# Second-layer sparse attention: edge and self weights moved into a PSUM bank, with hidden transposes narrowed to one bank

A Trainium2 kernel in raw Bass, reviewed for correctness before it was run.

## The reference

~~~python
import numpy as np
import jax
import jax.numpy as jnp
def _softmax(x, axis=-1):
    return jax.nn.softmax(x, axis=axis)
def _gelu(x):
    return jax.nn.gelu(x, approximate=True)
def _silu(x):
    return jax.nn.silu(x)
def _sigmoid(x):
    return jax.nn.sigmoid(x)
def _layernorm(x, axis=-1, eps=1e-05):
    m = jnp.mean(x, axis=axis, keepdims=True)
    v = jnp.var(x, axis=axis, keepdims=True)
    return (x - m) / jnp.sqrt(v + eps)
def _scatter_add(tgt, idx, src, axis=0):
    return tgt.at[idx].add(src)
def _segment_sum(src, seg, n):
    return jax.ops.segment_sum(src, seg, n)
kernel_name = 'mk_adj_resnorm_d2_adj_r2_380c8d'
def setup_inputs(seed: int=0):
    np.random.seed(seed)
    _w = jnp.asarray
    def _rec_inputs():
        import jax
        import jax.numpy as jnp
        _gk = jax.random.key(seed)
        x = -0.0004776 + 1.001 * jax.random.normal(jax.random.fold_in(_gk, 1), (2048, 512), jnp.float32)
        _a = jax.random.bernoulli(jax.random.fold_in(_gk, 2), 0.00195312, (2048, 2048))
        _a = jnp.logical_or(_a, jnp.eye(2048, dtype=bool))
        _af = _a.astype(jnp.float32)
        adj = _af
        return (x, adj)
    x, adj = _rec_inputs()
    def _L0_gnn_setup():
        import jax, jax.numpy as jnp
        import numpy as np
        N, H, E, HEADS = (1500, 512, 10000, 8)
        DK = H // HEADS
        key = jax.random.key(seed)
        k1, k2, k3, k4 = jax.random.split(key, 4)
        inst_feature = jax.random.normal(k1, (N, H), dtype=jnp.float32)
        rel_pair_index = jax.random.randint(k2, (E, 2), 0, N, dtype=jnp.int64)
        agg = jnp.zeros((N, N), dtype=jnp.float32)
        agg = agg.at[rel_pair_index[:, 0], rel_pair_index[:, 1]].set(1.0)
        agg = agg.at[jnp.arange(N), jnp.arange(N)].set(1.0)
        std = float(np.sqrt(2.0 / (H + DK)))
        Wq = jax.random.normal(k3, (H, H), dtype=jnp.float32) * std
        Wk = jax.random.normal(k4, (H, H), dtype=jnp.float32) * std
        bq = jnp.zeros((H,), dtype=jnp.float32)
        bk = jnp.zeros((H,), dtype=jnp.float32)
        return {'inst_feature': inst_feature, 'aggregator_matrix': agg, 'rel_pair_index': rel_pair_index, 'Wq': Wq, 'bq': bq, 'Wk': Wk, 'bk': bk}
    _L0_gnn_all = _L0_gnn_setup()
    _L0_gnn_in = {k: v for k, v in _L0_gnn_all.items() if k in ('rel_pair_index', 'Wq', 'bq', 'Wk', 'bk')}
    del _L0_gnn_all
    def _L1_gnn_setup():
        import jax, jax.numpy as jnp
        import numpy as np
        N = 2048
        D_IN = 512
        H = 16
        DH = D_IN // H
        ALPHA = 0.2
        MASK_VAL = -65500.0
        key = jax.random.key(seed)
        ks = jax.random.split(key, 7)
        x = jax.random.normal(ks[0], (N, D_IN), dtype=jnp.float32)
        adj = jax.random.randint(ks[1], (N, N), 0, 2).astype(jnp.float32)
        s = 1.0 / np.sqrt(D_IN)
        W_seq = jax.random.normal(ks[2], (D_IN, D_IN), dtype=jnp.float32) * s
        a1 = jax.random.normal(ks[3], (DH,), dtype=jnp.float32) / np.sqrt(DH)
        a2 = jax.random.normal(ks[4], (DH,), dtype=jnp.float32) / np.sqrt(DH)
        W_out = jax.random.normal(ks[5], (D_IN, D_IN), dtype=jnp.float32) * s
        b_out = jax.random.normal(ks[6], (D_IN,), dtype=jnp.float32) * 0.01
        return {'x': x, 'adj': adj, 'W_seq': W_seq, 'a1': a1, 'a2': a2, 'W_out': W_out, 'b_out': b_out}
    _L1_gnn_all = _L1_gnn_setup()
    _L1_gnn_in = {k: v for k, v in _L1_gnn_all.items() if k in ('W_seq', 'a1', 'a2', 'W_out', 'b_out')}
    del _L1_gnn_all
    return {'x': x, 'adj': adj, 'L0_gnn_rel_pair_index': _L0_gnn_in['rel_pair_index'], 'L0_gnn_Wq': _L0_gnn_in['Wq'], 'L0_gnn_bq': _L0_gnn_in['bq'], 'L0_gnn_Wk': _L0_gnn_in['Wk'], 'L0_gnn_bk': _L0_gnn_in['bk'], 'L1_gnn_W_seq': _L1_gnn_in['W_seq'], 'L1_gnn_a1': _L1_gnn_in['a1'], 'L1_gnn_a2': _L1_gnn_in['a2'], 'L1_gnn_W_out': _L1_gnn_in['W_out'], 'L1_gnn_b_out': _L1_gnn_in['b_out']}
def reference(x, adj, L0_gnn_rel_pair_index, L0_gnn_Wq, L0_gnn_bq, L0_gnn_Wk, L0_gnn_bk, L1_gnn_W_seq, L1_gnn_a1, L1_gnn_a2, L1_gnn_W_out, L1_gnn_b_out):
    import jax
    import jax.numpy as jnp
    def _L0_gnn_ref(inst_feature, aggregator_matrix, rel_pair_index, Wq, bq, Wk, bk):
        import jax, jax.numpy as jnp
        import numpy as np
        N, H, E, HEADS = (1500, 512, 10000, 8)
        DK = H // HEADS
        n = inst_feature.shape[0]
        sub = rel_pair_index[:, 0]
        obj = rel_pair_index[:, 1]
        q = (inst_feature[sub] @ Wq.T + bq).reshape(-1, HEADS, DK)
        k = (inst_feature[obj] @ Wk.T + bk).reshape(-1, HEADS, DK)
        att = ((q * k).sum(-1) / np.sqrt(DK)).T.astype(inst_feature.dtype)
        scores = jnp.zeros((HEADS, n, n), dtype=inst_feature.dtype)
        scores = scores.at[:, sub, obj].set(att)
        mask = (1.0 - aggregator_matrix).astype(bool)
        scores = jnp.where(mask[None], -jnp.inf, scores)
        di = jnp.arange(n)
        scores = scores.at[:, di, di].set(1e-07)
        attn = jax.nn.softmax(scores, axis=2)
        aggregator_factor = attn.sum(axis=0) / HEADS
        return aggregator_factor @ inst_feature
    def _L1_gnn_ref(x, adj, W_seq, a1, a2, W_out, b_out):
        import jax, jax.numpy as jnp
        import numpy as np
        N = 2048
        D_IN = 512
        H = 16
        DH = D_IN // H
        ALPHA = 0.2
        MASK_VAL = -65500.0
        seq = (x @ W_seq).reshape(N, H, DH)
        score1 = jnp.einsum('nhd,d->hn', seq, a1)
        score2 = jnp.einsum('nhd,d->hn', seq, a2)
        scores = score1[:, :, None] + score2[:, None, :]
        scores = jax.nn.leaky_relu(scores, negative_slope=ALPHA)
        scores = scores + (1.0 - adj)[None, :, :] * MASK_VAL
        attn = jax.nn.softmax(scores, axis=-1)
        hidden = jnp.einsum('hij,jhd->ihd', attn, seq).reshape(N, D_IN)
        hidden = hidden @ W_out + b_out
        return jax.nn.elu(hidden)
    x = _layernorm(x + _L0_gnn_ref(x, adj, L0_gnn_rel_pair_index, L0_gnn_Wq, L0_gnn_bq, L0_gnn_Wk, L0_gnn_bk), axis=-1)
    x = _layernorm(x + _L1_gnn_ref(x, adj, L1_gnn_W_seq, L1_gnn_a1, L1_gnn_a2, L1_gnn_W_out, L1_gnn_b_out), axis=-1)
    return x
_drawn_inputs = setup_inputs
def setup_inputs(seed=0):
    import zlib
    import numpy as np
    out = dict(_drawn_inputs(seed))
    spreads = {'L0_gnn_bq': (0.0, 2.0), 'L0_gnn_bk': (0.0, 2.0)}
    factors = {'L0_gnn_Wq': 54.134, 'L0_gnn_Wk': 74.306, 'L1_gnn_b_out': 7.141}
    for name, (base, spread) in spreads.items():
        noise = np.random.default_rng([zlib.crc32(name.encode()), seed]).standard_normal(out[name].shape)
        drawn = base * np.exp(spread * noise) if base else spread * noise
        out[name] = jnp.asarray(drawn.astype(out[name].dtype))
    for name, factor in factors.items():
        out[name] = (out[name] * factor).astype(out[name].dtype)
    return out
~~~

## The kernel before

This version passed the check below.

Parts that the change does not touch are left out, as marked.

~~~python
from contextlib import ExitStack
import numpy as np
import concourse.bass as bass
from concourse import mybir
ALU = mybir.AluOpType
ACT = mybir.ActivationFunctionType
X = mybir.AxisListType.X
F32 = mybir.dt.float32
F16 = mybir.dt.float16
BF16 = mybir.dt.bfloat16
I32 = mybir.dt.int32
P = 128
class Stage:
    def __init__(self, sem, steps):
        self.sem, self.n, self.at = sem, len(steps), {s: i for i, s in enumerate(steps)}
    def after(self, turn, step):
        return turn * self.n + (self.at[step] + 1)
def two_layer_graph_attention(nc, x, adj, pairs, Wq, bq, Wk, bk, W_seq, a1, a2, W_out, b_out, out):
    N, D = x.shape
    E = pairs.shape[0]
    NB = N // P
    KT = D // P
    H0, H1 = 8, 16
    D0, D1 = D // H0, D // H1
    HW = D1 + 1
    ROW = H1 * HW
    HALF = ROW // 2
    SLOPE, EPS, SELF = 0.2, 1e-5, 1e-7
    LONE = float(np.exp(-SELF))
    TC = E // P
    TAIL = E - TC * P
    T = TC + 1
    CH = 8
    KE = 4
    GE = KE + 1
    GR = 3
    KW = 18 + 32
    FEW = 3
    FAR = 5.0e6
    NONE = 1.0e9
    FEWER = P // 2
    LAST = NB - 4
    SENT = 11
    AGAIN = ((0, 4), (4, 6), (6, 10), (10, 16))
    assert N * N < FAR < 2 ** 23
    with ExitStack() as ctx:
        def sb(name, shape, dt=F32):
            return ctx.enter_context(nc.sbuf_tensor(name, shape, dt))
        def sem(name):
            return ctx.enter_context(nc.semaphore(name))
# ... lines 51 to 123 left out
        ps = ctx.enter_context(nc.psum_tensor("ps", [P, 8, 512], F32))
# ... lines 125 to 128 left out
        WT = part(arenaA, 0, [2, KT, D])
# ... lines 130 to 170 left out
        owner = nc.dram_tensor("owner", (N * N, 1), F32).ap()
        mtab = nc.dram_tensor("mtab", (N, H0), F32).ap()
        wtab = nc.dram_tensor("wtab", (N, 9), F32).ap()
        seqtab = nc.dram_tensor("seqtab", (N, ROW), F32).ap()
        etab = nc.dram_tensor("etab", (2, H1, N), F32).ap()
# ... lines 176 to 212 left out
        NCH = -(-T // CH)
# ... lines 214 to 235 left out
                      + ["rd", "hid", "end"])
        L_pe = Stage(sem("L_pe"), [f"j{j}" for j in range(NB)])
        c_eb = sem("c_eb")
        cnt_made, cnt_summed, bad_made, bad_summed, flag_made = (
            sem(n) for n in ("cnt_made", "cnt_summed", "bad_made", "bad_summed", "flag_made"))
        span_made, keys_spread, keys_saved, edges_made = (
            sem(n) for n in ("span_made", "keys_spread", "keys_saved", "edges_made"))
        tab_store, e_arg, e_exp, e_mul, e_agg, e_rec, e_hid = (
            sem(n) for n in ("tab_store", "e_arg", "e_exp", "e_mul", "e_agg", "e_rec", "e_hid"))
        e_gather = [sem(f"e_gather{k}") for k in range(GR)]
        sp_arg = sem("sp_arg")
        e_first = [sem("e_first0"), sem("e_first1")]
        s1_split, mxe_made = sem("s1_split"), sem("mxe_made")
        self_arg, self_made, self_exp, self_kept = (sem(n) for n in ("self_arg", "self_made", "self_exp", "self_kept"))
        own_laid, e_own, hot_made, late_link = (sem(n) for n in ("own_laid", "e_own", "hot_made", "late_link"))
        e_link = sem("e_link")
        opened = sem("opened")
        e_cap, stat, z_sum = sem("e_cap"), sem("stat"), sem("z_sum")
        def every_tile(eng, body, count):
            with eng.Fori(0, T) as u:
                with eng.If(u * P < count):
                    body(u)
        def misfits(eng):
            eng.wait_ge(flag_made, 1)
            return eng.value_load(badi[0:1, 0:1], min_val=0, max_val=4 * P)
        def how_many(eng):
            eng.wait_ge(nv_made, 1)
            return eng.value_load(nvali[0:1, 0:1], min_val=0, max_val=T * P)
        def parts_of(b):
            return ((0, FEW), (FEW, GE)) if b == 0 else ((0, GE),)
        def lots_of(b):
            return tuple((k, k + 1) for k in range(GE)) if b == 0 else ((0, 2), (2, GE))
        def weighed(b, k):
            before_b = sum(len(lots_of(a)) for a in range(b))
            return before_b + 1 + [lo <= k < hi for lo, hi in lots_of(b)].index(True)
        def bank(n, width=512):
            return ps[:, n, 0:width]
        RB = ps[:, 5:8, :].rearrange("p a b -> p (a b)")[:, 0:10 * P].rearrange("p (r e) -> p r e", r=10)
        R0 = ps[:, 6:8, :].rearrange("p a (r e) -> p (a r) e", e=P)
        NW = 2 * KT
        def x_again(b):
            return x_soon[:, b, :] if b < 4 else x_late[:, b, :]
        def turn_banks(b):
            k = 2 * (b % 2)
            return ps[:, k:k + 2, :].rearrange("p a c -> p (a c)").bitcast(F16).rearrange("p (j i) -> p j i", j=NB)
        def last_half(c):
            return bank((7, 0)[c])[:, c * D // 2:(c + 1) * D // 2]
        def half_bank(n):
            return ps[:, (2, 3, 6)[n % 3], 0:D // 2 + H1]
        def sent(b):
            return 16 * ((b - SENT) // 2 + 1)
        rows_of = part(arenaA, 0, [NB, ROW])
        seq = part(arenaA, 0, [NB, H1, HW])
        hid = rows_of[:, :, 0:D]
        x1 = ax
        HC = D // 2 + H1
# ... lines 292 to 315 left out
        G = part(spare, 6144, [GR, GE * H1, HW])
# ... lines 317 to 321 left out
        s2 = seq[:, :, :, D1]
        gm = sb("gm", [P, 3, H1])
        M2 = sb("M2", [P, H1])
        EF = part(arenaB, 3 * N + NB * (D1 + 1), [4, NB, H1])
        Fh = part(arenaB, 7696, [2, NB])
        rden = part(arenaB, 7728, [2, 8])
        z = part(scores, NB * 2 * H1, [2, NB, H1])
        Wo = part(spare, 0, [KT, D])
        hT = part(spare, 2048, [2, KT, P])
        zt = part(spare, 3072, [2, D])
        ze = part(spare, 4096, [2, D])
        zt2 = part(spare, 5120, [2, D])
        bo_at = 6144 + GR * GE * ROW
        bo = part(spare, bo_at, [D])
        sa = part(arenaB, 2 * NB * GE * H1, [4, NB, H1])
        selfp = part(arenaB, 2 * NB * GE * H1 + 4 * NB * H1, [NB, H1])
        block = ctx.enter_context(nc.Block())
        @block.sync
        def _(sp):
            def load_row(b):
                if b >= 2:
                    sp.wait_ge(row_cast, b - 1)
                sp.dma_start(arow[:, b % 2, :], adj[b * P:(b + 1) * P, :]).then_inc(c_row[b % 2], 16)
            def load_x(q):
                sp.dma_start(x_in[:, 4 * q:4 * q + 4, :],
                             x[4 * q * P:4 * (q + 1) * P, :].rearrange("(b p) d -> p b d", p=P)).then_inc(c_x[q], 16)
            sp.wait_ge(cleared, 1)
            sp.dma_start(pr[:, 0:TC, :], pairs[0:TC * P, :].rearrange("(p t) c -> p t c", p=P)).then_inc(c_pr, 16)
            sp.dma_start(pr[0:TAIL, TC, :], pairs[TC * P:E, :]).then_inc(c_pr, 16)
            load_row(0)
            load_x(0)
# ... lines 353 to 364 left out
            sp.dma_start(Wse, W_seq.rearrange("(b p) d -> p b d", p=P)).then_inc(c_we, 16)
            sp.dma_start(a12[:, 0, :], a1.rearrange("(o d) -> o d", o=1).to_broadcast([P, D1])).then_inc(c_a12, 16)
            sp.dma_start(a12[:, 1, :], a2.rearrange("(o d) -> o d", o=1).to_broadcast([P, D1])).then_inc(c_a12, 16)
            def send_row(b):
                sp.wait_ge(row_cast, b + 1)
# ... lines 370 to 390 left out
            for q, (lo, hi) in enumerate(AGAIN[1:]):
                sp.dma_start(x_late[:, lo:hi, :],
                             x[lo * P:hi * P, :].rearrange("(b p) d -> p b d", p=P)).then_inc(again[q + 1], 16)
            count = how_many(sp)
            with sp.If(FEWER < count):
# ... lines 396 to 439 left out
        def _(pool):
            g = nc.gpsimd
            g.memset(ident[:], 0.0).then_inc(masks, 1)
            g.memset(ones[:], 1.0).then_inc(masks, 1)
            g.memset(bias[:, 0:1], SELF).then_inc(masks, 1)
# ... lines 445 to 458 left out
            pool.wait_ge(masks, 10)
            g.tensor_copy(identh[:], ident[:]).then_inc(masks, 1)
            pool.wait_ge(idx_made, 1)
            for t in range(T):
# ... lines 463 to 524 left out
            with pool.If(misfit < 1):
                pool.wait_ge(tab_store, 16 * NB)
                for b in range(NB):
                    if b % 4 == 0:
                        pool.wait_ge(edges_made, b // 4 + 1)
                    if b >= GR:
                        pool.wait_ge(e_agg, b - GR + 1)
                    for k in range(GE):
                        landed = e_first[k // FEW] if b == 0 else e_gather[b % GR]
# ... lines 534 to 538 left out
        def _(pe):
            t = nc.tensor
            pe.wait_ge(masks, 11)
            def turn_rows(b):
# ... lines 543 to 545 left out
                for j in range(NB):
                    ins = t.transpose(turn_banks(b)[:, j, :], arowh[:, b % 2, j * P:(j + 1) * P], identh[:])
                    if j % 8 == 7:
                        ins.then_inc(row_turned, 1)
            def multiply(b, lo, hi):
                if lo == 0 and b < SENT:
                    pe.wait_ge(row_evac, 2 * (b + 1))
# ... lines 553 to 597 left out
            def pair_rows():
# ... lines 599 to 604 left out
                pe.wait_ge(ue_made, 1)
                t.transpose(ps[:, 1, 0:P], Ue[:], ident[:]).then_inc(rows_made, 1)
            def pair_sums():
                pe.wait_ge(u_saved, 1)
# ... lines 609 to 623 left out
            Q = NB // 4
# ... lines 625 to 653 left out
            def loop_a(u):
                D_, M_, S_ = A_dve, A_pe, A_act
# ... lines 656 to 719 left out
                        pe.wait_ge(s12_saved, n - 2)
                    for k in range(KT):
                        ins = t.matmul(half_bank(n), xT[:, b % 2, k, :], Wx[:, k, s, :], start=(k == 0),
                                       stop=(k == KT - 1))
                    ins.then_inc(seq_made, 1)
            def spread_keys(b):
                pe.wait_ge(span_made, b + 1)
                pe.wait_ge(s1_split, b + 1)
                if b >= 1:
                    pe.wait_ge(keys_saved, b)
                for k in range(KE):
                    ins = t.matmul(ps[:, 7, k * KW:(k + 1) * KW], span[:, b % 2, k * P:(k + 1) * P], ek[:, b, :],
                                   start=True, stop=True, skip_group_check=True)
                ins.then_inc(keys_spread, 1)
            def turn_hidden(b):
                if b >= 2:
                    pe.wait_ge(h_evac, b - 1)
                for k in range(KT):
                    ins = t.transpose(bank(4 + b % 2)[:, k * P:(k + 1) * P], hid[:, b, k * P:(k + 1) * P], ident[:])
                ins.then_inc(h_turned, 1)
            def project(b):
                if b == 0:
                    pe.wait_ge(o_load, 32)
                pe.wait_ge(bias_laid, b + 1)
                pe.wait_ge(h_evac, b + 1)
                for k in range(KT):
                    ins = t.matmul(bank(6 + b % 2), hT[:, b % 2, k, :], Wo[:, k, :], start=False, stop=(k == KT - 1),
                                   skip_group_check=True)
                ins.then_inc(z_made, 1)
            def project_half(c):
                b = NB - 1
                pe.wait_ge(bias_laid, NB + c)
                pe.wait_ge(h_evac, NB)
                for k in range(KT):
                    ins = t.matmul(last_half(c), hT[:, b % 2, k, :], Wo[:, k, c * D // 2:(c + 1) * D // 2], start=False,
# ... lines 755 to 778 left out
            def pe_first_norm():
# ... lines 780 to 797 left out
                pe.wait_ge(g_part, 1)
                t.transpose(ps[0:H1, 6, 0:P], gm[:, 0, :], ident[:]).then_inc(g_turned, 1)
                pe.wait_ge(g_diag, 1)
                pe.wait_ge(keys_saved, NB)
# ... lines 802 to 805 left out
            def pe_second_layer():
                misfit = misfits(pe)
                with pe.If(misfit < 1):
                    for b in range(NB):
                        if b == 1:
                            open_bank(6)
                            open_bank(7)
                        if b >= 2:
                            pe.wait_ge(e_hid, b - 1)
                            turn_hidden(b - 2)
                        if b >= 3:
                            project(b - 3)
                        pe.wait_ge(e_own, b + 1)
                        pe.wait_ge(hot_made, b + 1)
                        for k in range(1, GE):
                            pe.wait_ge(e_mul, weighed(b, k))
                            for c in range(2):
                                ins = t.matmul(bank(2 * (b % 2) + c, HALF), ehot[:, b % 2, k - 1, :],
                                               Grow[:, b % GR, k, c * HALF:(c + 1) * HALF],
                                               start=False, stop=(k == GE - 1), skip_group_check=True)
                        ins.then_inc(e_agg, 1)
                    pe.wait_ge(e_hid, NB - 1)
                    turn_hidden(NB - 2)
                    project(NB - 3)
                    pe.wait_ge(e_hid, NB)
                    turn_hidden(NB - 1)
                    project(NB - 2)
                    for c in range(2):
                        project_half(c)
                with pe.If(0 < misfit):
                    pe_dense()
                    pe.wait_ge(L_dve.sem, L_dve.n * H1)
# ... lines 838 to 857 left out
        def _(act):
# ... lines 859 to 869 left out
            def high(b):
                s.copy(xsplit[:, 0, b, :], x_in[:, b, :]).then_inc(high_done, 1)
            def save_turned(b):
                for k in range(2):
                    act.wait_ge(row_turned, 2 * b + k + 1)
                    s.copy(adjT[:, b, 8 * k:8 * k + 8, :], turn_banks(b)[:, 8 * k:8 * k + 8, :]).then_inc(row_evac, 1)
            def save_ax(b):
                act.wait_ge(ax_made, b + 1)
                s.copy(ax[:, b, :], bank(4 + b % 2)).then_inc(ax_saved, 1)
            cast_row(0)
            for q in range(4):
# ... lines 881 to 889 left out
            def block_step(b):
                if b + 1 < NB:
                    cast_row(b + 1)
                if b == 15:
                    act.wait_ge(rows_made, 1)
                    s.copy(Up[:], ps[:, 1, 0:P]).then_inc(u_saved, 1)
                if b < SENT:
                    save_turned(b)
                save_ax(b - 2)
                if b == 3:
                    for g in range(NW):
                        act.wait_ge(w_turned, g + 1)
                        s.copy(WT[:, g // KT, g % KT, :], bank(6 + g % 2)).then_inc(w_evac_a, 1)
                if b == 13:
                    act.wait_ge(so_turned, 1)
                    for w in range(2):
                        s.copy(xsoT[:, w].rearrange("p k e -> p (k e)"), bank(6 + w)).then_inc(so_evac, 1)
            def last_rows():
                for b in (NB - 2, NB - 1):
                    block_step(b)
                act.wait_ge(pair_step.sem, pair_step.after(0, "mx8"))
                s.activation(pe8[:, 3, :], pe8[:, 2, :], ACT.Exp).then_inc(ex8_made, 1)
                s.activation(pe8[:, 4, :], pe8[:, 0, :], ACT.Exp, scale=-1.0).then_inc(ex8_made, 1)
                s.activation(pe8[:, 5, :], pe8[:, 0, :], ACT.Exp, scale=-1.0, bias=bias[:, 0:1]).then_inc(ex8_made, 1)
                s.activation(gate[:, 4:5], bias[:, 1:2], ACT.Sqrt)
                save_ax(NB - 2)
            for b in range(2, NB - 2):
                block_step(b)
            def loop_a(u):
                act.wait_ge(A_pe.sem, A_pe.after(u, "turn"))
                for w in range(2):
                    s.copy(xsoT[:, w].rearrange("p k e -> p (k e)"), bank(1 + w)).then_inc(A_act.sem, 1)
                act.wait_ge(A_pe.sem, A_pe.after(u, "qk"))
                s.copy(ksbm, bank(4)).then_inc(A_act.sem, 1)
            def loop_b(u):
                act.wait_ge(B_dve.sem, B_dve.after(u, "cap"))
                s.activation(attv[:, 1, :], attv[:, 0, :], ACT.Exp).then_inc(B_act.sem, 1)
            def act_many_pairs(count):
                save_ax(NB - 1)
# ... lines 929 to 931 left out
                act.wait_ge(mx_made, 1)
                s.activation(rt[:, 1], rt[:, 0], ACT.Exp, scale=-1.0).then_inc(e_made, 1)
                s.activation(rt[:, 2], rt[:, 0], ACT.Exp, scale=-1.0, bias=bias[:, 0:1]).then_inc(e_made, 1)
                act.wait_ge(slow_wload, 16 * (KT + 1))
            def scale_x(b):
# ... lines 937 to 941 left out
                s.activation(bank(4 + b % 2), x_again(b), ACT.Identity,
                             scale=selfw[:, 1, b:b + 1]).then_inc(scaled, 1)
            def root(b):
                act.wait_ge(var_made, b + 1)
                s.activation(rstd[:, 0, b:b + 1], mv[:, b, 1:2], ACT.Sqrt, bias=bias[:, 1:2]).then_inc(root_made, 1)
            def save_xT(b):
                act.wait_ge(x_turned, b + 1)
                if b >= 2:
                    act.wait_ge(seq_made, 2 * b - 2)
                s.copy(xT[:, b % 2].rearrange("p k e -> p (k e)"), bank(b % 2)).then_inc(x_evac, 1)
            def save_seq(b):
                for k in range(2):
                    n = 2 * b + k
                    act.wait_ge(seq_made, n + 1)
                    s.copy(seq[:, b, 8 * k:8 * k + 8, 0:D1],
                           half_bank(n)[:, 0:D // 2].rearrange("p (h d) -> p h d", h=8)).then_inc(seq_saved, 1)
                    s.copy((s1, s2)[k][:, b, :], half_bank(n)[:, D // 2:D // 2 + H1]).then_inc(s12_saved, 1)
            def save_keys(b):
                act.wait_ge(keys_spread, b + 1)
                if b == 0:
                    act.wait_ge(summed, 4)
                if b % 4 == 0 and b >= 8:
                    act.wait_ge(edges_made, b // 4 - 1)
                s.copy(kbuf[:, b % 8].rearrange("p k c -> p (k c)"), ps[:, 7, 0:KE * KW]).then_inc(keys_saved, 1)
            def copy_turned(b):
                act.wait_ge(h_turned, b + 1)
                if b >= 2:
                    act.wait_ge(z_made, b - 1)
                s.copy(hT[:, b % 2].rearrange("p k e -> p (k e)"), bank(4 + b % 2)).then_inc(h_evac, 1)
            def lay_bias(b):
                if b == 0:
                    act.wait_ge(o_load, 32)
                    act.wait_ge(opened, 6)
                if b >= 2:
                    act.wait_ge(z_sum, b - 1)
                s.copy(bank(6 + b % 2), bo).then_inc(bias_laid, 1)
            def elu_part(b, measured=0):
                act.wait_ge(z_made, b + 1)
                if b >= 2:
                    act.wait_ge(z_used, b - 1)
                if measured > 0:
                    act.wait_ge(stat, 4 * measured)
                s.activation(zt[:, b % 2, :], bank(6 + b % 2), ACT.Relu, scale=-1.0).then_inc(z_neg, 1)
                act.wait_ge(z_neg, b + 1)
                s.activation(ze[:, b % 2, :], zt[:, b % 2, :], ACT.Exp, scale=-1.0).then_inc(z_exp, 1)
            def lay_half(c):
                if c == 0:
                    act.wait_ge(z_sum, NB - 2)
                else:
                    act.wait_ge(e_hid, NB - 1)
                s.copy(last_half(c), bo[:, c * D // 2:(c + 1) * D // 2]).then_inc(bias_laid, 1)
            def elu_half(c):
                b, cols = NB - 1, slice(c * D // 2, (c + 1) * D // 2)
                act.wait_ge(z_made, NB + c)
                act.wait_ge(z_used, b - 1)
                s.activation(zt[:, b % 2, cols], last_half(c), ACT.Relu, scale=-1.0).then_inc(z_neg, 1)
                act.wait_ge(z_neg, NB + c)
                s.activation(ze[:, b % 2, cols], zt[:, b % 2, cols], ACT.Exp, scale=-1.0).then_inc(z_exp, 1)
            def spread_of(b):
                act.wait_ge(z_used, b + 1)
                s.activation(zt[:, b % 2, :], x1[:, b, :], ACT.Identity, accum_out=stats[:, b, 0:1]).then_inc(stat, 1)
                act.wait_ge(stat, 4 * b + 1)
                s.activation(mv[:, b, 0:1], stats[:, b, 0:1], ACT.Identity, scale=-1.0 / D).then_inc(stat, 1)
                s.activation(stats[:, b, 1:2], stats[:, b, 0:1], ACT.Identity, scale=-float(D) ** -1.5).then_inc(stat, 1)
                act.wait_ge(stat, 4 * b + 3)
                s.activation(zt[:, b % 2, :], x1[:, b, :], ACT.Square, bias=stats[:, b, 1:2], scale=float(D) ** -0.5,
                             accum_out=mv[:, b, 1:2]).then_inc(stat, 1)
            def last_roots(lo, hi, k):
                s.activation(rstd[:, 0, lo:hi], mv[:, lo:hi, 1], ACT.Ln, bias=bias[:, 1:2]).then_inc(log_made, 1)
                act.wait_ge(log_made, k + 1)
                s.activation(rstd[:, 1, lo:hi], rstd[:, 0, lo:hi], ACT.Exp, scale=-0.5).then_inc(last_root, 1)
            def norm_of(b):
                act.wait_ge(last_root, b // 2 + 1)
                s.activation(stats[:, b, 2:3], mv[:, b, 0:1], ACT.Identity, scale=rstd[:, 1, b:b + 1]).then_inc(shift_made, 1)
                act.wait_ge(shift_made, b + 1)
                s.activation(x1[:, b, :], x1[:, b, :], ACT.Identity, bias=stats[:, b, 2:3],
                             scale=rstd[:, 1, b:b + 1]).then_inc(fin_a, 1)
            def act_first_norm(last_waits):
                act.wait_ge(fast_done if last_waits else pairs_ready, 1)
# ... lines 1021 to 1041 left out
                save_seq(NB - 1)
                save_keys(NB - 2)
                save_keys(NB - 1)
            def act_second_layer():
                misfit = misfits(act)
                with act.If(misfit < 1):
                    s.preload_act_table_set("natural_log_exp_and_others")
                    act.wait_ge(self_made, 1)
                    s.activation(sa[:, 2], sa[:, 1], ACT.Exp).then_inc(self_exp, 1)
                    for b in range(NB):
                        for lo, hi in parts_of(b):
                            n = b + 1 + (b > 0 or lo > 0)
                            a0, a2 = (earg[:, i, lo * H1:hi * H1] for i in (0, 2))
                            act.wait_ge(e_arg, n)
                            if n >= 2:
                                act.wait_ge(e_exp, n - 1)
                            s.activation(a2, a0, ACT.Relu, scale=-1.0).then_inc(e_cap, 1)
                            act.wait_ge(e_cap, n)
                            s.activation(G[:, b % GR, lo * H1:hi * H1, D1], a2, ACT.Exp, scale=-1.0).then_inc(e_exp, 1)
                        if b >= 2:
                            copy_turned(b - 2)
                        if b >= 4:
                            elu_part(b - 4, b - 5)
                        if b >= 5:
                            spread_of(b - 5)
                        if b >= 2:
                            lay_bias(b - 2)
                        if b >= 6 and b % 2 == 0:
                            act.wait_ge(stat, 4 * (b - 4))
                            last_roots(b - 6, b - 4, b // 2 - 3)
                        if b >= 7:
                            norm_of(b - 7)
                    elu_part(LAST, LAST - 1)
                    spread_of(LAST - 1)
# ... lines 1076 to 1097 left out
                with act.If(0 < misfit):
                    act.wait_ge(args_made, 1)
                    for k in range(2):
                        s.activation(EF[:, k], z[:, k], ACT.Exp).then_inc(exps_made, 1)
                    act.wait_ge(args_made, 2)
                    s.activation(EF[:, 2], z[:, 0], ACT.Exp).then_inc(exps_made, 1)
                    s.activation(EF[:, 3], z[:, 0], ACT.Exp, scale=SLOPE).then_inc(exps_made, 1)
                    for k in range(2):
                        act.wait_ge(s1_turned, k + 1)
                        s.copy(eT[0:H1, k, :], ps[0:H1, 0:4, :].rearrange("p a b -> p (a b)")).then_inc(s1_saved, 1)
                    for b in range(NB):
                        lay_bias(b)
# ... lines 1110 to 1124 left out
        def _(dve):
            v = nc.vector
            links, sp_args = [0], [0]
            SEG = N // 8
# ... lines 1129 to 1204 left out
            def attend():
# ... lines 1206 to 1217 left out
                v.tensor_tensor(diag, ident[:].unsqueeze(1).to_broadcast([P, 10, P]),
                                rowsrc[:].unsqueeze(2).to_broadcast([P, 10, P]), ALU.mult).then_inc(pair_step.sem, 1)
            def weigh_pairs():
                dve.wait_ge(rows_made, 1)
# ... lines 1222 to 1246 left out
            def share_pairs():
# ... lines 1248 to 1260 left out
                v.tensor_tensor(vsel[:], lead3[:].unsqueeze(2).to_broadcast([P, 3, NB]),
                                bsel[:].unsqueeze(1).to_broadcast([P, 3, NB]), ALU.mult).then_inc(pair_step.sem, 1)
                link(v.tensor_tensor(tmp[:, 10:11], tmp[:, 8:9], curS[:, H0:H0 + 1], ALU.mult))
                link(v.tensor_tensor(tmp[:, 11:12], tmp[:, 7:8], tmp[:, 10:11], ALU.subtract))
# ... lines 1265 to 1336 left out
            def loop_a(u):
                S = A_dve
# ... lines 1339 to 1409 left out
            def loop_put(u):
                S = O1_dve
# ... lines 1412 to 1418 left out
            def loop_get(u):
                S = O2_dve
# ... lines 1421 to 1426 left out
                own("blank")
                dve.wait_ge(O2_pool.sem, O2_pool.after(u, "first"))
                dve.wait_ge(b_own, 16 * (u + 1))
                v.scalar_tensor_tensor(cur[:, 10:11], winner[:], cur[:, 11:12], cur[:, 10:11], ALU.is_equal,
# ... lines 1431 to 1435 left out
            def loop_b(u):
                S = B_dve
# ... lines 1438 to 1444 left out
                dve.wait_ge(b_m, 16 * (u + 1))
                dve.wait_ge(B_pool.sem, B_pool.after(u, "first"))
                v.tensor_scalar_max(mg[:], mg[:], SELF).then_inc(S.sem, 1)
                own("mx")
# ... lines 1449 to 1461 left out
            def loop_c(u):
                S = C_dve
# ... lines 1464 to 1470 left out
                dve.wait_ge(c_gather, 32 * (u + 1))
                dve.wait_ge(C_pool.sem, C_pool.after(u, "first"))
                v.tensor_tensor(attv[:, 0, :], curS[:, 0:H0], tg[:, 0:H0], ALU.mult).then_inc(S.sem, 1)
                own("sp")
# ... lines 1475 to 1626 left out
            link(v.tensor_reduce(gm[0:H1, 2, 0:1], ps[0:H1, 6, 0:P], X, ALU.max))
            v.tensor_scalar(gm[0:H1, 1, :], ident[0:H1, 0:H1], gm[0:H1, 2, 0:1], None, ALU.mult).then_inc(g_diag, 1)
            v.tensor_tensor(sa[:, 0], s1, s2, ALU.add).then_inc(self_arg, 1)
            dve.wait_ge(self_arg, 1)
# ... lines 1631 to 1638 left out
            def sums(b):
                k = 2 * (b % 2)
                return ps[:, k:k + 2, 0:HALF].rearrange("p c (h e) -> p c h e", h=8)
            def heads(rows):
                return rows.rearrange("p (c h) e -> p c h e", c=2)
            def own_share(b):
                dve.wait_ge(self_kept, 1)
                dve.wait_ge(opened, 4)
                if b >= 2:
                    dve.wait_ge(e_hid, b - 1)
                v.tensor_tensor(sums(b), heads(seq[:, b]),
                                heads(selfp[:, b].unsqueeze(2)).to_broadcast([P, 2, 8, HW]), ALU.mult).then_inc(own_laid, 1)
            def add_nearest(b):
                dve.wait_ge(own_laid, b + 1)
                dve.wait_ge(e_mul, weighed(b, 0))
                v.tensor_tensor(sums(b), sums(b), heads(G[:, b % GR, 0:H1]), ALU.add).then_inc(e_own, 1)
            def finish(b):
                dve.wait_ge(e_agg, b + 1)
                v.reciprocal(sden[:, b % 2].rearrange("p (c h) -> p c h", c=2), sums(b)[:, :, :, D1]).then_inc(e_rec, 1)
                dve.wait_ge(e_rec, b + 1)
                v.tensor_tensor(heads(hid[:, b, :].rearrange("p (h d) -> p h d", h=H1)), sums(b)[:, :, :, 0:D1],
                                heads(sden[:, b % 2].unsqueeze(2)).to_broadcast([P, 2, 8, D1]), ALU.mult).then_inc(e_hid, 1)
            def self_args():
                v.tensor_tensor(sa[:, 1], s1, mB, ALU.add).then_inc(self_arg, 1)
                dve.wait_ge(self_arg, 3)
                v.scalar_tensor_tensor(sa[:, 3], sa[:, 1], SLOPE, sa[:, 1], ALU.mult, ALU.max).then_inc(self_arg, 1)
                dve.wait_ge(self_arg, 4)
                v.tensor_tensor(sa[:, 0], sa[:, 2], sa[:, 3], ALU.subtract).then_inc(self_arg, 1)
                v.tensor_tensor(mxe[:, :, 0:H1], sa[:, 3], lacks[:].unsqueeze(2).to_broadcast([P, NB, H1]),
                                ALU.add).then_inc(mxe_made, 1)
                dve.wait_ge(self_arg, 5)
                v.tensor_scalar_min(sa[:, 1], sa[:, 0], 0.0).then_inc(self_made, 1)
            def largest(c):
                rows = "p b (k h) -> p b k h"
                some = mxe[:, 4 * c:4 * c + 4, H1:].rearrange(rows, k=KE)
                v.tensor_tensor(some, s1e[:, 4 * c:4 * c + 4, H1:].rearrange(rows, k=KE),
                                M2[:].unsqueeze(1).unsqueeze(1).to_broadcast([P, 4, KE, H1]), ALU.add).then_inc(mxe_made, 1)
                dve.wait_ge(mxe_made, 2 * c + 3)
                v.scalar_tensor_tensor(some, some, SLOPE, some, ALU.mult, ALU.max).then_inc(mxe_made, 1)
            def arguments(b, lo, hi):
                first, most = (w[:, b, lo * H1:hi * H1] for w in (s1e, mxe))
                a0, a1_ = (earg[:, n, lo * H1:hi * H1] for n in range(2))
                v.tensor_tensor(a0, first, G[:, b % GR, lo * H1:hi * H1, D1], ALU.add).then_inc(sp_arg, 1)
                sp_args[0] += 1
                dve.wait_ge(sp_arg, sp_args[0])
# ... lines 1684 to 1694 left out
            def sparse():
# ... lines 1696 to 1702 left out
                dve.wait_ge(seq_made, 2 * NB)
                dve.wait_ge(x_evac, NB)
                dve.wait_ge(tab_store, 16 * NB)
                late(v.memset(seq[:, :, :, D1:HW], 1.0))
                def one_hots(b):
                    v.tensor_tensor(ehot[:, b % 2], iota[:, 0:P].unsqueeze(1).to_broadcast([P, KE, P]),
                                    erow[:, b * KE:(b + 1) * KE].unsqueeze(2).to_broadcast([P, KE, P]),
                                    ALU.is_equal).then_inc(hot_made, 1)
                def weigh(b, lo, hi):
                    dve.wait_ge(e_exp, b + 1 + (b > 0 or lo > 0))
                    for first, last in lots_of(b):
                        if not lo <= first < hi:
                            continue
                        some = G[:, b % GR, first * H1:last * H1]
                        v.tensor_tensor(some[:, :, 0:D1], some[:, :, 0:D1],
                                        some[:, :, D1:HW].to_broadcast([P, (last - first) * H1, D1]),
                                        ALU.mult).then_inc(e_mul, 1)
                        if first == 0:
                            add_nearest(b)
                own_share(0)
                one_hots(0)
                for lo, hi in parts_of(0):
                    dve.wait_ge(e_first[lo // FEW], 16 * (hi - lo))
                    arguments(0, lo, hi)
                    weigh(0, lo, hi)
                for b in range(1, NB):
                    if b == 1:
                        own_share(1)
                        one_hots(1)
                    dve.wait_ge(e_gather[b % GR], 16 * GE * (b // GR + (b % GR > 0)))
                    arguments(b, 0, GE)
                    if b >= 2:
# ... lines 1735 to 1755 left out
            def dense():
                ties = [0]
                def tie(ins):
                    ties[0] += 1
                    ins.then_inc(e_link, 1)
                    dve.wait_ge(e_link, ties[0])
                tie(v.tensor_tensor(EF[:, 0], s1, mB, ALU.add))
                tie(v.scalar_tensor_tensor(EF[:, 1], EF[:, 0], SLOPE, EF[:, 0], ALU.mult, ALU.max))
# ... lines 1764 to 1772 left out
                with dve.Fori(0, H1) as h:
                    L = L_dve
                    def own(step):
                        dve.wait_ge(L.sem, L.after(h, step))
                    v.tensor_scalar_mul(seqh[:, :, 0:D1], rows_of[:, :, bass.ds(h * HW, D1)], 1.0).then_inc(L.sem, 1)
                    v.tensor_scalar_mul(Fh.unsqueeze(3), EF[:, 2:4, :, bass.ds(h, 1)], 1.0).then_inc(L.sem, 1)
                    own("Fh")
                    dve.wait_ge(c_eb, 32 * (h + 1))
# ... lines 1781 to 1793 left out
                    O = ps[:, 0:2, 0:8 * (D1 + 1)].rearrange("p a (b d) -> p a b d", b=8)
                    v.reciprocal(rden.unsqueeze(3), O[:, :, :, D1:D1 + 1]).then_inc(L.sem, 1)
                    own("rd")
                    for a in range(2):
# ... lines 1798 to 1814 left out
_INS = ['x', 'adj', 'L0_gnn_rel_pair_index', 'L0_gnn_Wq', 'L0_gnn_bq', 'L0_gnn_Wk', 'L0_gnn_bk', 'L1_gnn_W_seq',
        'L1_gnn_a1', 'L1_gnn_a2', 'L1_gnn_W_out', 'L1_gnn_b_out']
_OUTS = [((2048, 512), 'float32')]
def kernel(**inputs):
# ... lines 1819 to 1824 left out
    for name in _INS:
        a = _np.ascontiguousarray(inputs[name])
        arrays[f"in_{name}_dram"] = a
        args.append(nc.dram_tensor(f"in_{name}_dram", a.shape, _mybir.dt.from_np(a.dtype), kind="ExternalInput").ap())
    for i, (shape, dtype) in enumerate(_OUTS):
        dt = _mybir.dt.from_np(_np.dtype(dtype))
        args.append(nc.dram_tensor(f"out_{i}_dram", shape, dt, kind="ExternalOutput").ap())
# ... lines 1832 to 1836 left out
~~~

## The change

The change keeps the softmax weights that VectorE multiplies by in PSUM bank 5, so the weighting and self-share products no longer take two SBUF tensor inputs. ScalarE writes each block's exponentials twice: into `wps` for the weighting, and into the `D1` column of `G` for the denominator, counted by the new `e_col`. To free bank 5, the hidden-state transposes all go through bank 4, and each waits for the previous copy-out.

~~~diff
--- before.py
+++ after.py
@@ -247,9 +247,9 @@
         e_first = [sem("e_first0"), sem("e_first1")]
         s1_split, mxe_made = sem("s1_split"), sem("mxe_made")
         self_arg, self_made, self_exp, self_kept = (sem(n) for n in ("self_arg", "self_made", "self_exp", "self_kept"))
         own_laid, e_own, hot_made, late_link = (sem(n) for n in ("own_laid", "e_own", "hot_made", "late_link"))
-        e_link = sem("e_link")
+        e_link, e_col = sem("e_link"), sem("e_col")
         opened = sem("opened")
         e_cap, stat, z_sum = sem("e_cap"), sem("stat"), sem("z_sum")
         def every_tile(eng, body, count):
             with eng.Fori(0, T) as u:
@@ -272,8 +272,10 @@
             return ps[:, n, 0:width]
         RB = ps[:, 5:8, :].rearrange("p a b -> p (a b)")[:, 0:10 * P].rearrange("p (r e) -> p r e", r=10)
         R0 = ps[:, 6:8, :].rearrange("p a (r e) -> p (a r) e", e=P)
         NW = 2 * KT
+        wps = ps[:, 5, 0:GR * GE * H1].rearrange("p (r w) -> p r w", r=GR)
+        selfp = ps[:, 5, GR * GE * H1:GR * GE * H1 + NB * H1].rearrange("p (b h) -> p b h", b=NB)
         def x_again(b):
             return x_soon[:, b, :] if b < 4 else x_late[:, b, :]
         def turn_banks(b):
             k = 2 * (b % 2)
@@ -333,9 +335,8 @@
         zt2 = part(spare, 5120, [2, D])
         bo_at = 6144 + GR * GE * ROW
         bo = part(spare, bo_at, [D])
         sa = part(arenaB, 2 * NB * GE * H1, [4, NB, H1])
-        selfp = part(arenaB, 2 * NB * GE * H1 + 4 * NB * H1, [NB, H1])
         block = ctx.enter_context(nc.Block())
         @block.sync
         def _(sp):
             def load_row(b):
@@ -731,12 +732,12 @@
                     ins = t.matmul(ps[:, 7, k * KW:(k + 1) * KW], span[:, b % 2, k * P:(k + 1) * P], ek[:, b, :],
                                    start=True, stop=True, skip_group_check=True)
                 ins.then_inc(keys_spread, 1)
             def turn_hidden(b):
-                if b >= 2:
-                    pe.wait_ge(h_evac, b - 1)
+                if b >= 1:
+                    pe.wait_ge(h_evac, b)
                 for k in range(KT):
-                    ins = t.transpose(bank(4 + b % 2)[:, k * P:(k + 1) * P], hid[:, b, k * P:(k + 1) * P], ident[:])
+                    ins = t.transpose(bank(4)[:, k * P:(k + 1) * P], hid[:, b, k * P:(k + 1) * P], ident[:])
                 ins.then_inc(h_turned, 1)
             def project(b):
                 if b == 0:
                     pe.wait_ge(o_load, 32)
@@ -818,8 +819,9 @@
                         pe.wait_ge(e_own, b + 1)
                         pe.wait_ge(hot_made, b + 1)
                         for k in range(1, GE):
                             pe.wait_ge(e_mul, weighed(b, k))
+                            pe.wait_ge(e_col, b + 1 + (b > 0 or k >= FEW))
                             for c in range(2):
                                 ins = t.matmul(bank(2 * (b % 2) + c, HALF), ehot[:, b % 2, k - 1, :],
                                                Grow[:, b % GR, k, c * HALF:(c + 1) * HALF],
                                                start=False, stop=(k == GE - 1), skip_group_check=True)
@@ -966,9 +968,9 @@
             def copy_turned(b):
                 act.wait_ge(h_turned, b + 1)
                 if b >= 2:
                     act.wait_ge(z_made, b - 1)
-                s.copy(hT[:, b % 2].rearrange("p k e -> p (k e)"), bank(4 + b % 2)).then_inc(h_evac, 1)
+                s.copy(hT[:, b % 2].rearrange("p k e -> p (k e)"), bank(4)).then_inc(h_evac, 1)
             def lay_bias(b):
                 if b == 0:
                     act.wait_ge(o_load, 32)
                     act.wait_ge(opened, 6)
@@ -1053,12 +1055,13 @@
                             n = b + 1 + (b > 0 or lo > 0)
                             a0, a2 = (earg[:, i, lo * H1:hi * H1] for i in (0, 2))
                             act.wait_ge(e_arg, n)
                             if n >= 2:
-                                act.wait_ge(e_exp, n - 1)
+                                act.wait_ge(e_col, n - 1)
                             s.activation(a2, a0, ACT.Relu, scale=-1.0).then_inc(e_cap, 1)
                             act.wait_ge(e_cap, n)
-                            s.activation(G[:, b % GR, lo * H1:hi * H1, D1], a2, ACT.Exp, scale=-1.0).then_inc(e_exp, 1)
+                            s.activation(wps[:, b % GR, lo * H1:hi * H1], a2, ACT.Exp, scale=-1.0).then_inc(e_exp, 1)
+                            s.activation(G[:, b % GR, lo * H1:hi * H1, D1], a2, ACT.Exp, scale=-1.0).then_inc(e_col, 1)
                         if b >= 2:
                             copy_turned(b - 2)
                         if b >= 4:
                             elu_part(b - 4, b - 5)
@@ -1650,8 +1653,9 @@
                                 heads(selfp[:, b].unsqueeze(2)).to_broadcast([P, 2, 8, HW]), ALU.mult).then_inc(own_laid, 1)
             def add_nearest(b):
                 dve.wait_ge(own_laid, b + 1)
                 dve.wait_ge(e_mul, weighed(b, 0))
+                dve.wait_ge(e_col, b + 1 + (b > 0))
                 v.tensor_tensor(sums(b), sums(b), heads(G[:, b % GR, 0:H1]), ALU.add).then_inc(e_own, 1)
             def finish(b):
                 dve.wait_ge(e_agg, b + 1)
                 v.reciprocal(sden[:, b % 2].rearrange("p (c h) -> p c h", c=2), sums(b)[:, :, :, D1]).then_inc(e_rec, 1)
@@ -1714,10 +1718,10 @@
                         if not lo <= first < hi:
                             continue
                         some = G[:, b % GR, first * H1:last * H1]
                         v.tensor_tensor(some[:, :, 0:D1], some[:, :, 0:D1],
-                                        some[:, :, D1:HW].to_broadcast([P, (last - first) * H1, D1]),
-                                        ALU.mult).then_inc(e_mul, 1)
+                                        wps[:, b % GR, first * H1:last * H1].unsqueeze(2).to_broadcast(
+                                            [P, (last - first) * H1, D1]), ALU.mult).then_inc(e_mul, 1)
                         if first == 0:
                             add_nearest(b)
                 own_share(0)
                 one_hots(0)
~~~

## The check

The check is the build for the chip, then a run in the instruction-level simulator with its race detector on. The run must end, and the outputs must be finite and agree with the reference within bounds. The ways it can end:

A. it passes
B. a data race: two accesses to the same memory (SBUF, PSUM or DRAM) that nothing orders, a PSUM bank conflict among them
C. a semaphore race: a wait that different increments can meet, or an increment or clear that is not ordered with a wait and can change what the wait sees
D. deadlock or hang: instructions wait on each other for ever, whether the build finds the cycle, the simulator stops, or the run times out
E. NaN or inf turns up in an output or on the way
F. wrong values: finite, but they differ from the reference by more than the check allows
G. a read of memory that was never written or still holds another tile's data, or an access out of bounds
H. the build refuses the kernel: no space, an operand or instruction that the hardware rules do not allow, or a check of the builder such as low-precision accumulation
I. the chip stops the program with an error

## The review, before the run

**Layout.** `wps` takes 3·5·16 = 240 columns of bank 5. `selfp` takes the next 16·16 = 256 and ends at 496 of 512, so there is no overlap. Both are fp32. `own_share` reads `seq` from SBUF and `selfp` from PSUM. The weighting reads `G` from SBUF and `wps` from PSUM. `add_nearest` still takes its second operand from `G`. No VectorE instruction has two PSUM tensor inputs. The writer of `selfp` is not shown; the `self_exp`/`self_kept` chain points to VectorE, which may write PSUM.

**Counts.** Block 0 has two parts and every later block one, so `e_exp` and `e_col` reach 1 and 2 in block 0, then b+2.
- PE's `b + 1 + (b > 0 or k >= FEW)` gives 1 for k=1,2 and 2 for k=3,4 at block 0, then b+2. Correct.
- `add_nearest` waits for 1, then b+2. Correct.
- ScalarE's `act.wait_ge(e_col, n - 1)` covers both readers of `a2` before Relu overwrites it, as the later Exp is the one counted.

**Bank 4 alone.** `turn_hidden(b)` now waits for `h_evac` ≥ b, meaning `copy_turned(b-1)` has finished. That copy needs `turn_hidden(b-1)` and `z_made` ≥ b-2, both issued earlier on PE. In the tail, `turn_hidden(15)` needs `copy_turned(14)`, which needs only `project(12)`. No cycle appears. PE no longer touches bank 5 in this phase.

**Reuse of `wps` slots.** ScalarE writes slot b%3 after `e_arg` of block b. VectorE signals that after `weigh(b-1)` in its own queue, so every older `wps` read precedes the write.

**`G` columns.** ScalarE's second Exp writes column `D1` while VectorE may be multiplying columns 0:D1. The elements are disjoint, and later readers of the whole row wait on `e_col`. Only a detector that compares ranges coarsely would object.

**Bank 5 shared by `selfp` and `wps`: least trusted.** Disjoint columns do not suffice. The Trainium skill's page "PSUM — Partial Sum Buffer" states that two engines touching one bank in one 32-partition quadrant at once collide, ScalarE against VectorE included, even at different columns. Both tensors span all partitions of bank 5, so every `own_share` read must be ordered against every `wps` write.

Blocks 0 and 1 are ordered. `own_share(0)` precedes `arguments(0, ...)`. `own_share(1)` follows a `weigh` that waited for `e_exp` ≥ 2, and precedes `arguments(1, 0, GE)`.

From block 2 on, the loop runs `arguments(b, 0, GE)` and then enters `if b >= 2:`, whose body is left out. `own_share(b)` needs `e_hid` ≥ b-1, so it follows `finish(b-2)`. `weigh(b)` contains `add_nearest(b)`, which needs `own_laid` ≥ b+1. The natural body is therefore `own_share(b)`, `one_hots(b)`, followed by `weigh(b)`.

That puts the `selfp[:, b]` read after the `e_arg` increment and before VectorE waits on `e_exp`. In the same interval ScalarE, released by `act.wait_ge(e_arg, n)`, runs Relu and then the Exp into `wps[:, b % GR, ...]`.

For b=2, ScalarE waits for `e_arg` 4 and writes bank 5, while VectorE needs only `self_kept`, `opened` and `e_hid` ≥ 1 to read it. Neither side waits for the other. This recurs for 14 blocks. The `own_share` product covers 528 elements per partition, so the read window is long. Before the change, `selfp` and the exponentials were in SBUF, where this overlap was harmless.

Elsewhere the kernel respects banks: `last_half` uses banks 7 and 0, and `save_turned` splits at a bank edge. Here no wait was added to `own_share`.

**Numerics.** Both Exps read the same `a2`, so numerator and denominator weights agree. Values should not change.

Chances: A 24, B 66, C 2, D 2, E 1, F 2, G 1, H 2, I 0.

Forecast: B

## The result

The version failed with a data race.

~~~text
PsumBankConflict: PSUM bank conflict (core 0): Activation WRITE(ps) and the earlier DVE READ(ps) both use PSUM bank 5, partitions 0-31, and nothing orders them: the earlier instruction is DVE instruction #596 and engine Activation is only synchronized with DVE instructions through #595. Two engines may not access one 2048-byte PSUM bank within the same 32-partition quadrant at the same time, reads included and whether or not their bytes overlap (here partitions 0-127 on DVE and 0-127 on Activation): the bank is one single-ported RAM per partition and the hardware does not arbitrate. On trn2 the NEFF runs to completion and NRT reports TRAINIUM_NC_ERROR_TYPE_PSUM_COLLISION (NRT_EXEC_COMPLETED_WITH_ERR, code 1004), a colliding read can return corrupted data and a colliding Activation or DVE write is mostly dropped; measured for every pairing of a PE write, an Activation read or write and a DVE read or write in one block, clean across quadrants and across banks. Order the two with a semaphore wait, or put them on different banks. (neuron-cc's scheduler fences such pairs, in a pass concourse does not run; Tile serializes the accesses to each PSUM bank.)
Prior Instruction I-8803 : DVE TensorTensor wait:S[e_hid]>=1 out=[dt.float32@ps_set:[[4096, 128], [512, 2], [1, 264]]] in=[dt.float32@arenaA_set+1056:[[8448, 128], [1, 528]], dt.float32@ps_set+2832:[[4096, 128], [1, 16], [0, 33]]] op=AluOpType.mult  update:S[own_laid]++1
Current Instruction I-6484 : ACT Activation wait:S[e_cap]>=4 out=[dt.float32@ps_set+2720:[[4096, 128], [1, 80]]] in=[dt.float32@stage_set+1184:[[4096, 128], [1, 80]], 0, -1, 0] func=ActivationFunctionType.Exp  update:S[e_exp]++1
~~~

## The repair

A later version passed the same check. Against the failing version:

~~~diff
--- before.py
+++ after.py
@@ -268,19 +268,18 @@
         def weighed(b, k):
             before_b = sum(len(lots_of(a)) for a in range(b))
             return before_b + 1 + [lo <= k < hi for lo, hi in lots_of(b)].index(True)
         def bank(n, width=512):
             return ps[:, n, 0:width]
         RB = ps[:, 5:8, :].rearrange("p a b -> p (a b)")[:, 0:10 * P].rearrange("p (r e) -> p r e", r=10)
         R0 = ps[:, 6:8, :].rearrange("p a (r e) -> p (a r) e", e=P)
         NW = 2 * KT
         wps = ps[:, 5, 0:GR * GE * H1].rearrange("p (r w) -> p r w", r=GR)
-        selfp = ps[:, 5, GR * GE * H1:GR * GE * H1 + NB * H1].rearrange("p (b h) -> p b h", b=NB)
         def x_again(b):
             return x_soon[:, b, :] if b < 4 else x_late[:, b, :]
         def turn_banks(b):
             k = 2 * (b % 2)
             return ps[:, k:k + 2, :].rearrange("p a c -> p (a c)").bitcast(F16).rearrange("p (j i) -> p j i", j=NB)
         def last_half(c):
             return bank((7, 0)[c])[:, c * D // 2:(c + 1) * D // 2]
         def half_bank(n):
             return ps[:, (2, 3, 6)[n % 3], 0:D // 2 + H1]
@@ -330,18 +329,19 @@
         z = part(scores, NB * 2 * H1, [2, NB, H1])
         Wo = part(spare, 0, [KT, D])
         hT = part(spare, 2048, [2, KT, P])
         zt = part(spare, 3072, [2, D])
         ze = part(spare, 4096, [2, D])
         zt2 = part(spare, 5120, [2, D])
         bo_at = 6144 + GR * GE * ROW
         bo = part(spare, bo_at, [D])
         sa = part(arenaB, 2 * NB * GE * H1, [4, NB, H1])
+        selfp = part(arenaB, 2 * NB * GE * H1 + 4 * NB * H1, [NB, H1])
         block = ctx.enter_context(nc.Block())
         @block.sync
         def _(sp):
             def load_row(b):
                 if b >= 2:
                     sp.wait_ge(row_cast, b - 1)
                 sp.dma_start(arow[:, b % 2, :], adj[b * P:(b + 1) * P, :]).then_inc(c_row[b % 2], 16)
             def load_x(q):
                 sp.dma_start(x_in[:, 4 * q:4 * q + 4, :],
~~~

## Which parts matter

Each of these was run through the same check:

- only the part of the repair at lines 339 to 339 (from `block = ctx.enter_context(nc.Block())`) of the failing version: passed the check

## Why

**The fault.** The change puts two tensors into PSUM bank 5:

- `wps = ps[:, 5, 0:GR * GE * H1]...`, columns 0 to 239, which ScalarE writes.
- `selfp = ps[:, 5, GR * GE * H1:...]`, columns 240 to 495, which VectorE reads in `own_share`.

Both span all 128 partitions. The columns do not overlap, but the hazard unit is the bank within a 32-partition quadrant. Every `own_share` read must therefore be ordered against every Exp into `wps`, and no wait was added for that.

**Reading the report.** Bank 5 starts at element 5·512 = 2560.

- The VectorE instruction reads `ps_set+2832`. That is 2560 + 240 + 2·16, so `selfp[:, 2]`. Its other input, `arenaA_set+1056`, is 2·528, so `seq[:, 2]`. With `wait:S[e_hid]>=1` and the update of `own_laid`, this is `own_share(2)`.
- The ScalarE instruction writes 80 columns at `ps_set+2720`. That is 2560 + 2·80, so slot 2 of `wps`. It waits for `e_cap` 4, and `n = b + 1 + (b > 0 or lo > 0)` is 4 at b=2. This is block 2's first Exp.

Before that Exp, ScalarE waits on `e_arg`, on `e_col` for the previous part and on its own `e_cap`. None of these is raised by `own_share(2)`. VectorE's `own_share(2)` waits on `self_kept`, `opened` and `e_hid`, and none of those is raised by the Exp. The report agrees: ScalarE is synchronized with VectorE through #595, and the read is #596.

Blocks 0 and 1 escape. `own_share(0)` and `own_share(1)` stand in front of `arguments` of their own block, and `own_share(1)` follows a `weigh` that waited on `e_exp`. The lines that place `own_share` from block 2 on are left out. The report shows that its read is not covered by the `e_arg` wait.

**The repair.** It defines `selfp` again as `part(arenaB, 2 * NB * GE * H1 + 4 * NB * H1, [NB, H1])`, in SBUF, as in the version that passed. `own_share` then no longer reads bank 5. What remains there in this phase is ScalarE writing `wps` and VectorE reading it in `weigh`, ordered by `e_exp` one way and by `e_arg` the other.

The run of parts shows that the inserted definition suffices. It stands after the PSUM definition and before `block`, so it rebinds the name and leaves the PSUM line dead. Deleting that line is tidying. This cures the fault, because the conflicting access no longer exists. The price is that `own_share` again takes two SBUF tensor inputs.

The `e_col` waits, the doubled Exp, `wps` itself and the narrowing of the transposes to bank 4 stand unchanged in the version that passed. None of them fails by itself; the Exp into `wps` is one side of the conflict, and it passes once `selfp` leaves the bank.

**Not settled.** Only the first conflict is reported. The same structure suggests one for each block from 2 to 15, but no run shows them. Which instruction #595 is, and where `finish` stands relative to `arguments`, is not printed. Calling `own_share(b)` before `arguments(b, 0, GE)` in every trip might order the pair and keep `selfp` in PSUM; not run.

## On a chip

It can do harm on a chip when the two accesses coincide in time: the read of `selfp` can return corrupted data, and the run can end with error 1004. The tool message adds that a colliding ScalarE write is mostly dropped, but the page named next records that a write colliding only with a read, as here, landed intact, and that reads near the edge of the overlap can be wrong even without the error. This rests on the tool message and on the Trainium skill's page "PSUM — Partial Sum Buffer", which measured ScalarE against VectorE collisions at disjoint columns. How often the two overlap in this kernel is not shown.

## The review in hindsight

The review was right in letter and in place. The deciding step was refusing to stop at "there is no overlap" in the column layout and then asking of bank 5 that "every `own_share` read must be ordered against every `wps` write". It checked blocks 0 and 1 by program order and closed them, then set ScalarE's `act.wait_ge(e_arg, n)` against VectorE's waits in `own_share(2)` and found that neither covers the other. It named "For b=2, ScalarE waits for `e_arg` 4", and the report shows that block and that pair of instructions.

A soft step is the order `own_share(b)`, `one_hots(b)` inside the left-out body. It was inferred from the semaphore needs and described as natural. The report confirms that the read is not covered by ScalarE's waits, but not the exact order of those calls.

## What to carry to other kernels

When tensors move from SBUF into PSUM, list every instruction on every engine that touches the destination bank, and order each cross-engine pair that shares a quadrant, even where the columns are disjoint. Waits that sufficed in SBUF need not order accesses to different bytes; two unrelated tensors packed into one bank can create new pairs that no existing semaphore covers. Check the steady-state trips as well as the first ones: here the early blocks call the reader before the signal that releases the writer, and block 2 was caught without that cover.
